# Recommender forward pass: batch-normalised MLPs, embedding gathers, pairwise interactions, sigmoid

A Trainium2 kernel in raw Bass, and a series of changes to it. Each change is traced through the code, then its result is given.

The kernel runs a 2048-row batch through a bottom MLP, 26 embedding gathers, pairwise dot products and a top MLP, with batch normalisation after each layer and a sigmoid at the end. SyncE loads indices and weights and stores the result, while GpSimd gathers embedding rows into three slots over five loop trips of three parts, plus a sixteenth part handled apart. TensorE transposes the gathered rows, forms the dot products and runs the dense layers in PSUM; ScalarE and VectorE copy PSUM out, apply ReLU and keep the normalisation statistics. Layer 1 of each MLP works on activations and weights split into a high and a low part. Hand-overs between engines are ordered by explicit semaphores, whose counts in the loops follow the part, block or chunk number.

## The inputs

The reference program's inputs, by name, type and shape:

~~~text
r_dense_inputs: float32 [2048, 13]
r_sparse_inputs: int32 [2048, 26]
L0_rec_emb_tables: float32 [26, 12500, 64]
L0_rec_bot_W0: float32 [13, 512]
L0_rec_bot_b0: float32 [512]
L0_rec_bot_g0: float32 [512]
L0_rec_bot_beta0: float32 [512]
L0_rec_bot_W1: float32 [512, 256]
L0_rec_bot_b1: float32 [256]
L0_rec_bot_g1: float32 [256]
L0_rec_bot_beta1: float32 [256]
L0_rec_bot_W2: float32 [256, 64]
L0_rec_bot_b2: float32 [64]
L0_rec_bot_g2: float32 [64]
L0_rec_bot_beta2: float32 [64]
L0_rec_top_W0: float32 [415, 512]
L0_rec_top_b0: float32 [512]
L0_rec_top_g0: float32 [512]
L0_rec_top_beta0: float32 [512]
L0_rec_top_W1: float32 [512, 256]
L0_rec_top_b1: float32 [256]
L0_rec_top_g1: float32 [256]
L0_rec_top_beta1: float32 [256]
L0_rec_top_W2: float32 [256, 1]
L0_rec_top_b2: float32 [1]
L0_rec_top_g2: float32 [1]
L0_rec_top_beta2: float32 [1]
~~~

## The kernel

This version passes the check below. Parts that the changes do not touch are left out, as marked.

~~~python
from contextlib import ExitStack
import concourse.bass as bass
from concourse import mybir
F32 = mybir.dt.float32
F32R = mybir.dt.float32r
I32 = mybir.dt.int32
U32 = mybir.dt.uint32
ALU = mybir.AluOpType
ACT = mybir.ActivationFunctionType
P = 128
B = 2048
NF = 26
V = NF + 1
D = 64
VOCAB = 12500
DENSE = 13
H0, H1 = 512, 256
K0, K1 = H0 // P, H1 // P
EPS = 1e-5
QUAD = 32
NQ = P // QUAD
ZC = 7
UNIT = P // 2
PARTS = B // (2 * UNIT)
SLOTS = 3
LOOPS = (PARTS - 1) // SLOTS
LAST = PARTS - 1
LAST_SLOT = LAST % SLOTS
LAST_GROUPS = ((0, 8), (8, 12), (12, 13))
HALF = H0 // 2
TP = NF // 2
GROUP = 4
GROUPS = -(-TP // GROUP)
RX = UNIT // NQ
ZM = NF
CHUNK = 512
CHUNKS = B // CHUNK
CU = CHUNK // UNIT
PW = NF
FIRST_COLS = slice(0, SLOTS * PW)
LATER_COLS = slice(SLOTS * PW, PARTS * PW)
PARAMS = {}
# ... lines 43 to 47 left out
NPARAM = sum(w for _, w in PARAMS.values())
def group_pairs(g):
    return range(g * GROUP, min((g + 1) * GROUP, TP))
def quadrant_columns(q):
    return min(ZC, NF - ZC * q)
def rec_program(nc, idx, table, dense_t, params, identity, bw0, bw1, bw2, tw0x, twx, tw1, out):
    ctx = ExitStack()
    with ctx:
        def sb(name, shape, dt=F32):
            return ctx.enter_context(nc.sbuf_tensor(name, shape, dt))
        def ps(name, shape):
            return ctx.enter_context(nc.psum_tensor(name, shape, F32))
        def sem(name):
            return ctx.enter_context(nc.semaphore(name))
        idx_raw = sb("idx_raw", [P, PARTS * PW], I32)
        idx_neg = sb("idx_neg", [P, PARTS * PW])
        idx_wrapped = sb("idx_wrapped", [P, PARTS * PW])
        idx_clamped = sb("idx_clamped", [P, (PARTS + SLOTS) * PW])
        table_base = sb("table_base", [P, PW], I32)
        stage = sb("stage", [P, SLOTS, PW], U32)
        emb = sb("emb", [P, SLOTS, TP, 2, D])
        emb_last = emb[:, LAST_SLOT, :, :, :].rearrange("p k h d -> p (k h d)").rearrange(
            "p (h k d) -> p h k d", h=2, k=TP)
        TT = sb("TT", [P, 2, UNIT, V])
        Zs = sb("Zs", [P, ZC, 2 * UNIT])
        pre0 = sb("pre0", [P, 2, HALF])
        x_all = sb("x_all", [P, B])
        h0_part = sb("h0_part", [P, K0, 2 * UNIT])
        hidden0 = {"hi": sb("hidden0_hi", [P, K0, B], F32R), "lo": sb("hidden0_lo", [P, K0, B], F32R)}
        hidden1 = sb("hidden1", [P, K1, B])
        dense_sb = hidden1[0:DENSE, 0, :]
        par = sb("par", [P, NPARAM])
        ident = sb("ident", [P, P])
        bw0_sb = sb("bw0_sb", [DENSE, H0])
        w1_sb = {"bot": sb("bw1_sb", [P, K0, H1]), "top": sb("tw1_sb", [P, K0, H1])}
        w1_scaled = {"hi": sb("w1_hi", [P, K0, H1], F32R), "lo": sb("w1_lo", [P, K0, H1], F32R)}
        bw2_sb = sb("bw2_sb", [P, K1, 2 * D])
        w2_scaled = sb("w2_scaled", [P, K1, 2 * D])
        tw0_sb = sb("tw0_sb", [P, ZC, H0])
        twx_sb = sb("twx_sb", [P, H0])
        stats = {("bot", 0): sb("stats_b0", [P, K0, CHUNKS, 6]), ("bot", 1): sb("stats_b1", [P, K1, CHUNKS, 6]),
                 ("bot", 2): sb("stats_b2", [P, 1, CHUNKS, 6]), ("top", 0): sb("stats_t0", [P, K0, LAST, 6]),
                 ("top", 1): sb("stats_t1", [P, K1, CHUNKS, 6])}
        merged = sb("merged", [P, K0, 9])
        norm = {key: sb("norm_%s%d" % key, [P, 10, K0]) for key in
                [(n, l) for n in ("bot", "top") for l in range(3)]}
        moments = {key: sb("moments_%s%d" % key, [P, K0, 2]) for key in stats}
        bias1 = {"bot": sb("bias1_bot", [P, K1]), "top": sb("bias1_top", [P, K1])}
        bias2 = {"bot": sb("bias2_bot", [P, 1]), "top": sb("bias2_top", [P, 1])}
        shift_w1 = sb("shift_w1", [P, H1])
        shift_w2 = sb("shift_w2", [P, K1])
        tw2_rep = sb("tw2_rep", [P, K1, QUAD])
        ones = sb("ones", [P, P])
        idle_operand = sb("idle_operand", [P, CHUNK], mybir.dt.bfloat16)
        eps_col = sb("eps_col", [P, 1])
        mean_of = sb("mean_of", [P, P])
        logits = sb("logits", [P, CHUNK])
        logit_sum = sb("logit_sum", [P, 1])
        neg_mean = sb("neg_mean", [P, 1])
        logit_sq = sb("logit_sq", [P, CHUNK])
        sq_sum = sb("sq_sum", [P, 1])
        prob = sb("prob", [P, CHUNK])
        tr_bank = [ps("tr_bank%d" % k, [P, GROUP * P]) for k in range(2)]
        z_bank = [ps("z_bank%d" % k, [P, 512]) for k in range(2)]
        l0_bank = [ps("l0_bank%d" % k, [P, 512]) for k in range(K0)]
        last_tr_bank = [tr_bank[0], tr_bank[1], z_bank[1]]
        out_bank = [bank[:, :] for bank in l0_bank]
        small = tr_bank[1]
        h0_block = [z_bank[0], z_bank[1]]
        first_idx_loaded = sem("first_idx_loaded")
        idx_loaded = sem("idx_loaded")
        bottom_loaded = sem("bottom_loaded")
        bw1_loaded = sem("bw1_loaded")
        ident_loaded = sem("ident_loaded")
        top_loaded = sem("top_loaded")
        base_ready = sem("base_ready")
        idx_step = sem("idx_step")
        cleared = sem("cleared")
        consts_ready = sem("consts_ready")
        slot_open = sem("slot_open")
        part_started = sem("part_started")
        landed = [[sem("landed%d_%d" % (s, g)) for g in range(GROUPS)] for s in range(SLOTS)]
# ... lines 130 to 136 left out
        z_taken_a = sem("z_taken_a")
        l0_done = sem("l0_done")
        l0_relu = sem("l0_relu")
        top0_stats = sem("top0_stats")
        h0_hi = sem("h0_hi")
        h0_f32 = sem("h0_f32")
        h0_lo = {net: sem("h0_lo_" + net) for net in ("bot", "top")}
        w1_lo = {net: sem("w1_lo_" + net) for net in ("bot", "top")}
        shift_summed = {net: sem("shift_summed_" + net) for net in ("bot", "top")}
        earlier_stats = sem("earlier_stats")
        last_transposed = sem("last_transposed")
        last_tt_v = sem("last_tt_v")
        last_tt_a = sem("last_tt_a")
        last_z_done = sem("last_z_done")
        last_taken_v = sem("last_taken_v")
        last_taken_a = sem("last_taken_a")
        last_l0 = sem("last_l0")
        pre0_a = sem("pre0_a")
        pre0_v = sem("pre0_v")
# ... lines 156 to 180 left out
        def p_col(net, what, layer):
            at, width = PARAMS[net, what, layer]
            return par[:, at:at + width]
        def layer_width(net, layer):
            return PARAMS[net, "b", layer][1]
        def take_z(copy, bank, h, quadrants, x0=0, x1=RX):
            for j in quadrants:
                src = bank[QUAD * j:QUAD * j + V, x0 * ZM:x1 * ZM].rearrange("p (x c) -> p x c", c=ZM)
                for q in range(NQ):
                    w = quadrant_columns(q)
                    dst = Zs[QUAD * q:QUAD * q + V, 0:w, :].rearrange(
                        "p c (h x j) -> p h x j c", h=2, j=NQ)[:, h, x0:x1, j, :]
                    last = copy(dst, src[:, :, ZC * q:ZC * q + w])
            return last
        def last_blocks(g):
            k0, k1 = LAST_GROUPS[g]
            return [(k, min(k + 2, k1)) for k in range(k0, k1, 2)]
        def last_tt(copy, h, g, f):
            nb, n0 = len(last_blocks(g)), 2 * LAST_GROUPS[g][0]
            src = last_tr_bank[g][f * D:(f + 1) * D, 0:nb * P].rearrange("p (j e b) -> p j e b", j=nb, e=2)
            if g == len(LAST_GROUPS) - 1:
                return copy(TT[0:D, h, :, n0:n0 + 2].rearrange("p b e -> p e b"), src[:, 0, :, :])
            dst = TT[0:D, h, :, n0:n0 + 4 * nb].rearrange("p b (j n) -> p j n b", n=4)
            return copy(dst[:, :, 2 * f:2 * f + 2, :], src)
        def upper_copies(n):
            return n - n // len(LAST_GROUPS)
        def last_columns(h):
            return slice(LAST * 2 * UNIT + h * UNIT, LAST * 2 * UNIT + (h + 1) * UNIT)
        def act_copy(dst, src):
            return nc.scalar.activation(dst, src, ACT.Copy)
        block = ctx.enter_context(nc.Block())
        @block.sync
        def _(sp):
            sp.dma_start(idx_raw[:, FIRST_COLS], idx[:, FIRST_COLS]).then_inc(first_idx_loaded, 16)
            sp.dma_start(idx_raw[:, LATER_COLS], idx[:, LATER_COLS]).then_inc(idx_loaded, 16)
            sp.dma_start(dense_sb[:, :], dense_t).then_inc(bottom_loaded, 16)
            sp.dma_start(bw0_sb[:, :], bw0).then_inc(bottom_loaded, 16)
            sp.dma_start(par[:, :], params).then_inc(bottom_loaded, 16)
            sp.dma_start(w1_sb["bot"][:, :, :], bw1.rearrange("(k p) n -> p k n", p=P)).then_inc(bw1_loaded, 16)
            for dup in range(2):
                sp.dma_start(bw2_sb[:, :, dup * D:(dup + 1) * D],
                             bw2.rearrange("(k p) n -> p k n", p=P)).then_inc(bw1_loaded, 16)
            sp.dma_start(ident[:, :], identity).then_inc(ident_loaded, 16)
            sp.dma_start(tw0_sb[:, :, :], tw0x).then_inc(top_loaded, 16)
            sp.dma_start(twx_sb[:, :], twx).then_inc(top_loaded, 16)
            sp.dma_start(w1_sb["top"][:, :, :], tw1.rearrange("(k p) n -> p k n", p=P)).then_inc(top_loaded, 16)
            sp.wait_ge(prob_ready, 1)
            sp.dma_start(out, prob[0:P:QUAD, :]).then_inc(stored, 16)
            sp.wait_ge(stored, 16)
        @block.gpsimd
        def _(pool):
            for e in range(2):
                pool.iota(table_base[e * UNIT:(e + 1) * UNIT, :], pattern=[[2 * VOCAB, TP], [0, 2]],
                          base=e * VOCAB, channel_multiplier=0).then_inc(base_ready, 1)
            with pool.Fori(0, LOOPS) as it:
                for s in range(SLOTS):
                    pool.wait_ge(slot_open, it * SLOTS + (s + 1))
                    pool.sem_inc(part_started, 1)
                    for k in range(TP):
                        for h in range(2):
                            col = 2 * k + h
                            pool.indirect_dma_start(
                                out=emb[:, s, k, h, :], out_offset=None, in_=table,
                                in_offset=bass.IndirectOffsetOnAxis(ap=stage[:, s, col:col + 1], axis=0),
                            ).then_inc(landed[s][k // GROUP], 16)
            pool.wait_ge(slot_open, PARTS)
            pool.sem_inc(part_started, 1)
            for h in range(2):
                for g, (k0, k1) in enumerate(LAST_GROUPS):
                    for k in range(k0, k1):
                        col = 2 * k + h
                        pool.indirect_dma_start(
                            out=emb_last[:, h, k, :], out_offset=None, in_=table,
                            in_offset=bass.IndirectOffsetOnAxis(ap=stage[:, LAST_SLOT, col:col + 1], axis=0),
                        ).then_inc(landed_last[h][g], 16)
            for n, o in enumerate((0, 2, 1, 3)):
                pool.wait_ge(last_hi, n + 1)
                part = slice(LAST * 2 * UNIT, B)
                pool.tensor_tensor(hidden0["lo"][:, o, part], h0_part[:, o, :], hidden0["hi"][:, o, part],
                                   ALU.subtract).then_inc(last_lo, 1)
        @block.tensor
        def _(pe):
            def keep_clock(n, bank):
                for _ in range(n):
                    nc.tensor.matmul(bank[:, :], idle_operand[:, 0:P], idle_operand[:, :], start=True, stop=True)
            def layer_out(net, layer, k):
                if k >= len(out_bank):
                    pe.wait_ge(relu_done[net, layer], k - len(out_bank) + 1)
                return out_bank[k % len(out_bank)]
            def fold_shift(net, weights, layer, width):
                pe.wait_ge(coef_ready[net, layer], 1)
                shift = norm[net, layer][:, 9, :]
                kn = layer_width(net, layer)
                for o in range(width):
                    for k in range(kn):
                        mm = nc.tensor.matmul(small[:, o:o + 1], weights[:, k, o * P:(o + 1) * P],
                                              shift[:, k:k + 1], start=(k == 0), stop=(k == kn - 1))
                mm.then_inc(fold_done[net, layer], 1)
            def layer1(net):
                order = [(0, scaled_v, 1), (2, scaled_a, 1), (1, scaled_v, 2), (3, scaled_a, 2)]
                pe.wait_ge(h0_lo[net], CHUNKS * K0 if net == "bot" else LAST * K0)
                if net == "top":
                    pe.wait_ge(last_lo, K0)
                for ch in range(CHUNKS):
                    if ch == 1:
                        pe.wait_ge(shift_summed[net], K0)
                        for o in range(K1):
                            fold = nc.tensor.matmul(small[:, o:o + 1], shift_w1[:, o * P:(o + 1) * P],
                                                    ones[:, 0:1], start=True, stop=True)
                        fold.then_inc(fold_done[net, 0], 1)
                    for o in range(K1):
                        bank = layer_out(net, 1, ch * K1 + o)
                        for n, (k, scaled, count) in enumerate(order):
                            if ch == 0 and o == 0:
                                pe.wait_ge(scaled[net, 0], count)
                            for part in ("hi", "lo"):
                                nc.tensor.matmul(bank, w1_scaled["hi"][:, k, o * P:(o + 1) * P],
                                                 hidden0[part][:, k, ch * CHUNK:(ch + 1) * CHUNK],
                                                 start=(n == 0 and part == "hi"), stop=False)
                        for n, (k, _, _) in enumerate(order):
                            if ch == 0 and o == 0:
                                pe.wait_ge(w1_lo[net], n + 1)
                            mm = nc.tensor.matmul(bank, w1_scaled["lo"][:, k, o * P:(o + 1) * P],
                                                  hidden0["hi"][:, k, ch * CHUNK:(ch + 1) * CHUNK],
                                                  start=False, stop=(n == K0 - 1))
                        mm.then_inc(mm_done[net, 1], 1)
# ... lines 307 to 312 left out
            pe.wait_ge(bw1_loaded, 48)
            pe.wait_ge(relu_done["bot", 0], CHUNKS * K0)
            layer1("bot")
            pe.wait_ge(bias_ready["bot", 0], 1)
            fold_shift("bot", bw2_sb, 1, 1)
            pe.wait_ge(scaled_v["bot", 1], 1)
            pe.wait_ge(relu_done["bot", 1], CHUNKS * K1)
            for ch in range(CHUNKS):
                bank = layer_out("bot", 2, ch)
# ... lines 322 to 365 left out
            def last_transposes(h, g):
                pe.wait_ge(landed_last[h][g], (LAST_GROUPS[g][1] - LAST_GROUPS[g][0]) * 16)
                for c, (k, k_end) in enumerate(last_blocks(g)):
                    tr = nc.tensor.transpose(last_tr_bank[g][0:(k_end - k) * D, c * P:(c + 1) * P],
                                             emb_last[:, h, k:k_end, :].rearrange("p k d -> p (k d)"),
                                             ident[:, :])
                tr.then_inc(last_transposed, 1)
            def last_z(h):
                pe.wait_ge(last_tt_v, (h + 1) * len(LAST_GROUPS))
                pe.wait_ge(last_tt_a, upper_copies((h + 1) * len(LAST_GROUPS)))
                pe.wait_ge(tt_x_written, PARTS)
                for y in range(2):
                    for x in range(y * RX // 2, (y + 1) * RX // 2):
                        for j in range(NQ):
                            one = TT[0:D, h, x * NQ + j, :]
                            mm = nc.tensor.matmul(z_bank[y][QUAD * j:QUAD * j + V, x * ZM:(x + 1) * ZM],
                                                  one, one[:, 1:V], start=True, stop=True)
                    mm.then_inc(last_z_done, 1)
            def last_layer0(h, t, columns):
                for c in columns:
                    for f in range(2):
                        acc = l0_bank[t][f * UNIT:(f + 1) * UNIT, 0:P]
                        cols = slice(f * HALF + t * P, f * HALF + (t + 1) * P)
                        if c < 0:
                            mm = nc.tensor.matmul(acc, x_all[:, last_columns(h)], twx_sb[:, cols],
                                                  start=True, stop=False)
                        else:
                            mm = nc.tensor.matmul(acc, Zs[:, c, h * UNIT:(h + 1) * UNIT],
                                                  tw0_sb[:, c, cols], start=False, stop=(c == ZC - 1))
                return mm
            def last_back(h, t, copied, relu):
                pe.wait_ge(copied, h + 1)
                if h > 0:
                    pe.wait_ge(relu, h)
                nc.tensor.transpose(l0_bank[2 + t][:, 0:P], pre0[:, h, t * P:(t + 1) * P],
                                    ident[:, :]).then_inc(last_backs, 1)
            def last_layer0_with_back(h):
                pe.wait_ge(last_taken_v, (h + 1) * 2)
                pe.wait_ge(last_taken_a, (h + 1) * 2)
                last_layer0(h, 0, range(-1, ZC)).then_inc(last_l0, 1)
                last_layer0(h, 1, range(-1, 3))
                last_back(h, 0, pre0_a, last_relu_a)
                last_layer0(h, 1, range(3, ZC)).then_inc(last_l0, 1)
# ... lines 409 to 413 left out
            keep_clock(2, tr_bank[1])
            pe.wait_ge(l0_relu, LAST * K0)
            last_layer0_with_back(0)
            last_transposes(1, 1)
# ... lines 418 to 427 left out
            pe.wait_ge(scaled_v["top", 1], 1)
            pe.wait_ge(relu_done["top", 1], CHUNKS * K1)
            for k in range(K1):
                for j in range(CHUNKS):
# ... lines 432 to 450 left out
        def _(act):
            def relu_blocks(net, layer, blocks, dest, bias):
                for n, (o, ch) in enumerate(blocks):
                    act.wait_ge(mm_done[net, layer], n + 1)
                    nc.scalar.activation(dest[:, o, ch * CHUNK:(ch + 1) * CHUNK], out_bank[n % len(out_bank)],
                                         ACT.Relu, bias=bias[:, o:o + 1]).then_inc(relu_done[net, layer], 1)
            def std(net, layer, var, ready, count):
                act.wait_ge(ready, count)
                nc.scalar.activation(norm[net, layer][:, 1, 0:layer_width(net, layer)], var, ACT.Sqrt,
                                     bias=eps_col[:, :]).then_inc(std_ready[net, layer], 1)
            def layer_std(net, layer):
                std(net, layer, moments[net, layer][:, 0:layer_width(net, layer), 1], bn_step[net, layer], 1)
            def layer1(net):
                layer_std(net, 0)
                act.wait_ge(scale_ready[net, 0], 1)
                for k in range(K0 // 2, K0):
                    nc.scalar.activation(w1_scaled["hi"][:, k, :], w1_sb[net][:, k, :], ACT.Copy,
                                         scale=norm[net, 0][:, 8, k:k + 1]).then_inc(scaled_a[net, 0], 1)
                act.wait_ge(bias_ready[net, 0], 1)
                relu_blocks(net, 1, [(o, ch) for ch in range(CHUNKS) for o in range(K1)], hidden1, bias1[net])
            act.wait_ge(bottom_loaded, 48)
            for n in range(CHUNKS * K0):
                ch, o = divmod(n, K0)
                bank, bias = out_bank[n % len(out_bank)], p_col("bot", "b", 0)[:, o:o + 1]
                act.wait_ge(mm_done["bot", 0], n + 1)
                nc.scalar.activation(hidden0["hi"][:, o, ch * CHUNK:(ch + 1) * CHUNK], bank, ACT.Relu,
                                     bias=bias).then_inc(h0_hi, 1)
                if n >= 2:
                    act.wait_ge(h0_lo["bot"], n - 1)
                nc.scalar.activation(h0_block[n % 2][:, :], bank, ACT.Relu,
                                     bias=bias).then_inc(relu_done["bot", 0], 1)
            act.wait_ge(bw1_loaded, 48)
            layer1("bot")
            layer_std("bot", 1)
            act.wait_ge(bias_ready["bot", 1], 1)
            relu_blocks("bot", 2, [(0, ch) for ch in range(CHUNKS)], x_all[:, :].rearrange("p (a b) -> p a b", a=1),
                        bias2["bot"])
            layer_std("bot", 2)
            act.wait_ge(coef_ready["bot", 2], 1)
# ... lines 490 to 492 left out
            act.wait_ge(cleared, 1)
            with act.Fori(0, LOOPS) as it:
                for s in range(SLOTS):
                    i = it * SLOTS + s
                    for h in range(2):
                        half = slice(h * D, (h + 1) * D)
                        last = nc.scalar.activation(TT[half, 0, :, NF:V].rearrange("p b v -> p (b v)"),
                                                    x_all[half, bass.ds(i * (2 * UNIT) + h * UNIT, UNIT)],
                                                    ACT.Copy)
                    last.then_inc(tt_x_written, 1)
                    for h in range(2):
                        act.wait_ge(z_done, i * 2 + (h + 1))
                        take_z(act_copy, z_bank[h], h, (2, 3)).then_inc(z_taken_a, 1)
                    for o in range(K0):
                        act.wait_ge(l0_done, i * K0 + (o + 1))
# ... lines 508 to 512 left out
            for h in range(2):
                last = nc.scalar.activation(TT[0:D, h, :, NF:V].rearrange("p b v -> p (b v)"),
                                            x_all[0:D, last_columns(h)], ACT.Copy)
            last.then_inc(tt_x_written, 1)
            def last_upper(h, g):
                act.wait_ge(last_transposed, h * len(LAST_GROUPS) + g + 1)
                last_tt(act_copy, h, g, 1).then_inc(last_tt_a, 1)
            for h in range(2):
                for g in range(h, len(LAST_GROUPS) - 1):
                    last_upper(h, g)
                for y in range(2):
                    act.wait_ge(last_z_done, h * 2 + y + 1)
                    take_z(act_copy, z_bank[y], h, (2, 3), y * RX // 2, (y + 1) * RX // 2).then_inc(last_taken_a, 1)
                if h == 0:
                    last_upper(1, 0)
# ... lines 528 to 530 left out
                for f in range(2):
                    last = nc.scalar.activation(h0_part[:, 2 * f, h * UNIT:(h + 1) * UNIT],
                                                l0_bank[2][:, f * UNIT:(f + 1) * UNIT], ACT.Relu,
                                                bias=p_col("top", "b", 0)[:, 2 * f:2 * f + 1])
                last.then_inc(last_relu_a, 1)
            for o, relu in ((0, last_relu_a), (2, last_relu_a), (1, last_relu_v), (3, last_relu_v)):
                act.wait_ge(relu, 2)
                nc.scalar.activation(hidden0["hi"][:, o, LAST * 2 * UNIT:B], h0_part[:, o, :],
                                     ACT.Copy).then_inc(last_hi, 1)
            act.wait_ge(top_loaded, 48)
# ... lines 541 to 543 left out
            act.wait_ge(bias_ready["top", 1], 1)
            nc.scalar.activation(logits[:, :], out_bank[0], ACT.Relu, bias=bias2["top"][:, :],
                                 accum_out=logit_sum[:, :]).then_inc(logit_summed, 1)
            act.wait_ge(logit_summed, 1)
            act.wait_ge(mean_ready, 1)
            nc.scalar.activation(logit_sq[:, :], logits[:, :], ACT.Square, bias=neg_mean[:, :],
                                 accum_out=sq_sum[:, :]).then_inc(sq_summed, 1)
            std("top", 2, out_bank[2][:, 0:1], sqmean_done, 1)
            act.wait_ge(coef_ready["top", 2], 1)
            nc.scalar.activation(prob[:, :], logits[:, :], ACT.Sigmoid,
                                 scale=norm["top", 2][:, 8, 0:1],
                                 bias=norm["top", 2][:, 9, 0:1]).then_inc(prob_ready, 1)
        @block.vector
        def _(dve):
            def chain(semaphore, count):
                done = [count]
                def step(ins):
                    done[0] += 1
                    ins.then_inc(semaphore, 1)
                    dve.wait_ge(semaphore, done[0])
                return step
            def block_stats(net, layer, blocks, src):
                for n, (o, ch) in enumerate(blocks):
                    dve.wait_ge(relu_done[net, layer], n + 1)
                    last = nc.vector.bn_stats(stats[net, layer][:, o, ch, :],
                                              src[:, o, ch * CHUNK:(ch + 1) * CHUNK])
                last.then_inc(stats_done[net, layer], 1)
                dve.wait_ge(stats_done[net, layer], 1)
            def scale_of(net, layer, step):
# ... lines 573 to 576 left out
                nc.vector.tensor_tensor(v[:, 3, 0:w], v[:, 2, 0:w], p_col(net, "g", layer), ALU.mult)
                step(nc.vector.tensor_tensor(v[:, 4, 0:w], v[:, 2, 0:w], v[:, 2, 0:w], ALU.mult))
                step(nc.vector.scalar_tensor_tensor(out=v[:, 5, 0:w], in0=v[:, 4, 0:w], scalar=-0.5,
                                                    in1=v[:, 0, 0:w], op0=ALU.mult, op1=ALU.mult))
                nc.vector.scalar_tensor_tensor(out=v[:, 8, 0:w], in0=v[:, 5, 0:w], scalar=1.5, in1=v[:, 3, 0:w],
                                               op0=ALU.add, op1=ALU.mult).then_inc(scale_ready[net, layer], 1)
                dve.wait_ge(scale_ready[net, layer], 1)
            def aggregate(net, layer, blocks):
                for k in blocks:
                    tuples = (merged[:, k, :] if (net, layer) == ("top", 0)
                              else stats[net, layer][:, k, :, :].rearrange("p a b -> p (a b)"))
                    last = nc.vector.bn_aggr(moments[net, layer][:, k, :], tuples)
                return last
            def coefficients(net, layer, scale_weights=None, blocks=None):
                v = norm[net, layer]
                w = layer_width(net, layer)
                step = chain(bn_step[net, layer], 0)
                step(aggregate(net, layer, range(w) if blocks is None else blocks))
                mean, var = moments[net, layer][:, 0:w, 0], moments[net, layer][:, 0:w, 1]
                step(nc.vector.tensor_scalar_add(v[:, 0, 0:w], var, EPS))
                scale_of(net, layer, step)
                if scale_weights:
                    scale_weights()
                step(nc.vector.tensor_tensor(v[:, 7, 0:w], v[:, 8, 0:w], mean, ALU.mult))
                nc.vector.tensor_tensor(v[:, 9, 0:w], p_col(net, "beta", layer), v[:, 7, 0:w],
                                        ALU.subtract).then_inc(coef_ready[net, layer], 1)
            def layer1(net, blocks=None):
                def scale_w1():
                    for k in range(K0 // 2):
                        nc.vector.tensor_scalar_mul(w1_scaled["hi"][:, k, :], w1_sb[net][:, k, :],
                                                    norm[net, 0][:, 8, k:k + 1]).then_inc(scaled_v[net, 0], 1)
                    for k, hi, count in ((0, scaled_v, 1), (2, scaled_a, 1), (1, scaled_v, 2), (3, scaled_a, 2)):
                        dve.wait_ge(hi[net, 0], count)
                        nc.vector.scalar_tensor_tensor(
                            out=w1_scaled["lo"][:, k, :], in0=w1_sb[net][:, k, :], scalar=norm[net, 0][:, 8, k:k + 1],
                            in1=w1_scaled["hi"][:, k, :], op0=ALU.mult, op1=ALU.subtract).then_inc(w1_lo[net], 1)
                coefficients(net, 0, scale_w1, blocks)
                dve.wait_ge(coef_ready[net, 0], 1)
                step = chain(shift_summed[net], 0)
                shift = norm[net, 0][:, 9, :]
                step(nc.vector.tensor_scalar_mul(shift_w1[:, :], w1_sb[net][:, 0, :], shift[:, 0:1]))
                for k in range(1, K0):
                    step(nc.vector.scalar_tensor_tensor(
                        out=shift_w1[:, :], in0=w1_sb[net][:, k, :], scalar=shift[:, k:k + 1],
                        in1=shift_w1[:, :], op0=ALU.mult, op1=ALU.add))
                dve.wait_ge(fold_done[net, 0], 1)
                nc.vector.tensor_tensor(bias1[net][:, :], small[:, 0:K1], p_col(net, "b", 1),
                                        ALU.add).then_inc(bias_ready[net, 0], 1)
                block_stats(net, 1, [(o, ch) for ch in range(CHUNKS) for o in range(K1)], hidden1)
            def make_rows(step, cols):
                step(nc.vector.tensor_scalar(idx_neg[:, cols], idx_raw[:, cols], 0.0, float(VOCAB),
                                             ALU.is_lt, ALU.mult))
                step(nc.vector.tensor_tensor(idx_wrapped[:, cols], idx_raw[:, cols], idx_neg[:, cols], ALU.add))
                step(nc.vector.tensor_scalar(idx_clamped[:, cols], idx_wrapped[:, cols], 0.0, float(VOCAB - 1),
                                             ALU.max, ALU.min))
            def stage_part(s, cols):
                nc.vector.tensor_tensor(stage[:, s, :], idx_clamped[:, cols], table_base[:, :],
                                        ALU.add).then_inc(slot_open, 1)
            dve.wait_ge(first_idx_loaded, 16)
            step = chain(idx_step, 0)
            make_rows(step, FIRST_COLS)
            dve.wait_ge(base_ready, 2)
            for s in range(SLOTS):
                stage_part(s, slice(s * PW, (s + 1) * PW))
            dve.wait_ge(idx_loaded, 16)
            make_rows(step, LATER_COLS)
            nc.vector.memset(Zs[:, :, :], 0.0).then_inc(cleared, 1)
            nc.vector.memset(idx_clamped[:, PARTS * PW:(PARTS + SLOTS) * PW], 0.0).then_inc(consts_ready, 1)
            nc.vector.memset(idle_operand[:, :], 0.0).then_inc(consts_ready, 1)
            nc.vector.memset(ones[:, :], 1.0).then_inc(consts_ready, 1)
            nc.vector.memset(eps_col[:, :], EPS).then_inc(consts_ready, 1)
            nc.vector.memset(mean_of[:, :], 1.0 / (QUAD * B)).then_inc(consts_ready, 1)
            dve.wait_ge(consts_ready, 5)
            dve.wait_ge(bottom_loaded, 48)
            for n in range(CHUNKS * K0):
                ch, o = divmod(n, K0)
                dve.wait_ge(relu_done["bot", 0], n + 1)
                nc.vector.bn_stats(stats["bot", 0][:, o, ch, :], h0_block[n % 2][:, :])
                dve.wait_ge(h0_hi, n + 1)
                cols = slice(ch * CHUNK, (ch + 1) * CHUNK)
                nc.vector.tensor_tensor(hidden0["lo"][:, o, cols], h0_block[n % 2][:, :],
                                        hidden0["hi"][:, o, cols], ALU.subtract).then_inc(h0_lo["bot"], 1)
            dve.wait_ge(h0_lo["bot"], CHUNKS * K0)
            dve.wait_ge(bw1_loaded, 48)
            layer1("bot")
            coefficients("bot", 1)
            for k in range(K1):
                last = nc.vector.tensor_scalar_mul(w2_scaled[:, k, :], bw2_sb[:, k, :], norm["bot", 1][:, 8, k:k + 1])
            last.then_inc(scaled_v["bot", 1], 1)
            dve.wait_ge(fold_done["bot", 1], 1)
            nc.vector.tensor_tensor(bias2["bot"][:, :], small[:, 0:1], p_col("bot", "b", 2),
                                    ALU.add).then_inc(bias_ready["bot", 1], 1)
            block_stats("bot", 2, [(0, ch) for ch in range(CHUNKS)], x_all[:, :].rearrange("p (a b) -> p a b", a=1))
            coefficients("bot", 2)
            dve.wait_ge(cleared, 1)
            with dve.Fori(0, LOOPS) as it:
                for s in range(SLOTS):
                    i = it * SLOTS + s
                    for g in range(GROUPS):
                        n0, w = 2 * group_pairs(g)[0], 2 * len(group_pairs(g))
                        dve.wait_ge(transposed, i * GROUPS + (g + 1))
                        nc.vector.tensor_copy(
                            TT[:, 0, :, n0:n0 + w].rearrange("p b n -> p n b"),
                            tr_bank[g % 2][:, 0:w * UNIT].rearrange("p (n b) -> p n b", n=w),
                        ).then_inc(tt_written, 1)
                    stage_part(s, bass.ds((i + SLOTS) * PW, PW))
                    for h in range(2):
                        dve.wait_ge(z_done, i * 2 + (h + 1))
                        take_z(nc.vector.tensor_copy, z_bank[h], h, (0, 1)).then_inc(z_taken_v, 1)
                    for o in range(K0):
                        dve.wait_ge(l0_relu, i * K0 + (o + 1))
                        nc.vector.bn_stats(stats["top", 0][:, o, bass.ds(i, 1), :].rearrange("p a b -> p (a b)"),
                                           h0_part[:, o, :]).then_inc(top0_stats, 1)
                        part = bass.ds(i * (2 * UNIT), 2 * UNIT)
                        nc.vector.tensor_tensor(hidden0["lo"][:, o, part], h0_part[:, o, :],
                                                hidden0["hi"][:, o, part], ALU.subtract).then_inc(h0_lo["top"], 1)
            def last_stats(o):
                nc.vector.bn_stats(merged[:, o, 3:9], h0_part[:, o, :]).then_inc(top0_stats, 1)
            def last_lower(h, g):
                dve.wait_ge(last_transposed, h * len(LAST_GROUPS) + g + 1)
                last_tt(nc.vector.tensor_copy, h, g, 0).then_inc(last_tt_v, 1)
            def last_take(h):
                for y in range(2):
                    dve.wait_ge(last_z_done, h * 2 + y + 1)
                    take_z(nc.vector.tensor_copy, z_bank[y], h, (0, 1), y * RX // 2,
                           (y + 1) * RX // 2).then_inc(last_taken_v, 1)
            def last_pre0(h):
                dve.wait_ge(last_l0, h * 2 + 2)
                nc.vector.tensor_copy(pre0[:, h, P:HALF], l0_bank[1][:, 0:P]).then_inc(pre0_v, 1)
            def last_relu(h):
                dve.wait_ge(last_backs, h * 2 + 2)
                for f in range(2):
                    o = 2 * f + 1
                    last = nc.vector.tensor_scalar(h0_part[:, o, h * UNIT:(h + 1) * UNIT],
                                                   l0_bank[3][:, f * UNIT:(f + 1) * UNIT],
                                                   p_col("top", "b", 0)[:, o:o + 1], 0.0, ALU.add, ALU.max)
                last.then_inc(last_relu_v, 1)
            for g in range(len(LAST_GROUPS)):
                last_lower(0, g)
            last_take(0)
            last_lower(1, 0)
            dve.wait_ge(top0_stats, LAST * K0)
            nc.vector.memset(merged[:, :, 0:1], float(LAST * 2 * UNIT))
            for o in range(K0):
                last = nc.vector.bn_aggr(merged[:, o, 1:3],
                                         stats["top", 0][:, o, :, :].rearrange("p a b -> p (a b)"))
            last.then_inc(earlier_stats, 1)
            dve.wait_ge(earlier_stats, 1)
            nc.vector.tensor_scalar_mul(merged[:, :, 2:3], merged[:, :, 2:3],
                                        float(LAST * 2 * UNIT)).then_inc(earlier_stats, 1)
            last_pre0(0)
            last_lower(1, 1)
            last_lower(1, 2)
            last_relu(0)
            last_take(1)
            dve.wait_ge(last_relu_a, 2)
            last_stats(0)
            last_stats(2)
            last_pre0(1)
            dve.wait_ge(earlier_stats, 2)
            dve.wait_ge(top0_stats, LAST * K0 + 2)
            aggregate("top", 0, (0, 2))
            last_relu(1)
            dve.wait_ge(last_relu_v, 2)
            last_stats(1)
            last_stats(3)
            dve.wait_ge(top0_stats, PARTS * K0)
            layer1("top", (1, 3))
            def scale_w2():
                for k in range(K1):
                    last = nc.vector.tensor_scalar(tw2_rep[:, k, :], ones[:, 0:QUAD],
                                                   p_col("top", "W", 2)[:, k:k + 1],
                                                   norm["top", 1][:, 8, k:k + 1], ALU.mult, ALU.mult)
                last.then_inc(scaled_v["top", 1], 1)
            coefficients("top", 1, scale_w2)
            dve.wait_ge(coef_ready["top", 1], 1)
# ... lines 753 to 766 left out
def kernel(**inputs):
    import numpy as np
    import concourse.bacc as bacc
    from concourse import mybir as mb
    from concourse.bass_utils import run_bass_kernel_spmd as run
    def get(name):
        return np.ascontiguousarray(inputs[name])
    def columns(vec):
        return vec.reshape(-1, P).T
    dense_t = get("r_dense_inputs").T
    idx = get("r_sparse_inputs").reshape(PARTS, 2, UNIT, TP, 2)
    idx = idx.transpose(4, 2, 0, 3, 1).reshape(P, PARTS * PW)
    params = np.zeros((P, NPARAM), np.float32)
    for (net, what, layer), (at, width) in PARAMS.items():
        vec = get("L0_rec_%s_%s%d" % (net, what, layer)).reshape(-1)
        if vec.size < P:
            vec = np.tile(vec, P // vec.size)
        params[:, at:at + width] = columns(vec)
    w0 = get("L0_rec_top_W0")
    twx = np.zeros((P, H0), np.float32)
    twx[0:D] = w0[0:D]
    tw0x = np.zeros((P, ZC, H0), np.float32)
    for row, (n, m) in enumerate(zip(*np.triu_indices(V, k=1))):
        q, c = divmod(m - 1, ZC)
        tw0x[QUAD * q + n, c] = w0[D + row]
    arrays = {
        "idx": np.ascontiguousarray(idx),
        "table": get("L0_rec_emb_tables").reshape(NF * VOCAB, D),
        "dense_t": np.ascontiguousarray(dense_t),
        "params": params,
        "identity": np.eye(P, dtype=np.float32),
        "bw0": get("L0_rec_bot_W0"), "bw1": get("L0_rec_bot_W1"), "bw2": get("L0_rec_bot_W2"),
        "tw0x": tw0x, "twx": twx, "tw1": get("L0_rec_top_W1"),
    }
    nc = bacc.Bacc("TRN2", target_bir_lowering=False, num_devices=1)
    args = [nc.dram_tensor(k, a.shape, mb.dt.from_np(a.dtype), kind="ExternalInput").ap() for k, a in arrays.items()]
    out = nc.dram_tensor("out", (CHUNKS, CHUNK), mb.dt.float32, kind="ExternalOutput").ap()
# ... lines 804 to 807 left out
~~~

## The check

Each version is built for the chip and then run in the instruction-level simulator with its race detector on. The run must end, and the outputs must be finite and agree with the reference within bounds. A version can fail by a data race (a PSUM bank conflict among them), a semaphore race, a deadlock, NaN or inf, wrong values, a read of memory that it has not written, or a refusal by the build. The simulator fills memory that was never written with NaN and refuses most reads of bytes that still belong to an earlier tile.

## Change 1, to the kernel above

This one passes the check and is taken as given; a later change starts from it.

~~~diff
--- before.py
+++ after.py
@@ -72,7 +72,8 @@
         Zs = sb("Zs", [P, ZC, 2 * UNIT])
         pre0 = sb("pre0", [P, 2, HALF])
         x_all = sb("x_all", [P, B])
-        h0_part = sb("h0_part", [P, K0, 2 * UNIT])
+        h0_block = sb("h0_block", [P, 2, CHUNK])
+        h0_part = h0_block[:, 0, :].rearrange("p (k b) -> p k b", k=K0)
         hidden0 = {"hi": sb("hidden0_hi", [P, K0, B], F32R), "lo": sb("hidden0_lo", [P, K0, B], F32R)}
         hidden1 = sb("hidden1", [P, K1, B])
         dense_sb = hidden1[0:DENSE, 0, :]
~~~

## Change 2, on top of change 1

~~~diff
--- before.py
+++ after.py
@@ -87,9 +87,8 @@
         tw0_sb = sb("tw0_sb", [P, ZC, H0])
         twx_sb = sb("twx_sb", [P, H0])
         stats = {("bot", 0): sb("stats_b0", [P, K0, CHUNKS, 6]), ("bot", 1): sb("stats_b1", [P, K1, CHUNKS, 6]),
-                 ("bot", 2): sb("stats_b2", [P, 1, CHUNKS, 6]), ("top", 0): sb("stats_t0", [P, K0, LAST, 6]),
+                 ("bot", 2): sb("stats_b2", [P, 1, CHUNKS, 6]), ("top", 0): sb("stats_t0", [P, K0, PARTS, 6]),
                  ("top", 1): sb("stats_t1", [P, K1, CHUNKS, 6])}
-        merged = sb("merged", [P, K0, 9])
         norm = {key: sb("norm_%s%d" % key, [P, 10, K0]) for key in
                 [(n, l) for n in ("bot", "top") for l in range(3)]}
         moments = {key: sb("moments_%s%d" % key, [P, K0, 2]) for key in stats}
@@ -107,14 +106,13 @@
         neg_mean = sb("neg_mean", [P, 1])
         logit_sq = sb("logit_sq", [P, CHUNK])
         sq_sum = sb("sq_sum", [P, 1])
-        prob = sb("prob", [P, CHUNK])
+        prob = sb("prob", [P, UNIT, CU])
         tr_bank = [ps("tr_bank%d" % k, [P, GROUP * P]) for k in range(2)]
         z_bank = [ps("z_bank%d" % k, [P, 512]) for k in range(2)]
         l0_bank = [ps("l0_bank%d" % k, [P, 512]) for k in range(K0)]
         last_tr_bank = [tr_bank[0], tr_bank[1], z_bank[1]]
         out_bank = [bank[:, :] for bank in l0_bank]
         small = tr_bank[1]
-        h0_block = [z_bank[0], z_bank[1]]
         first_idx_loaded = sem("first_idx_loaded")
         idx_loaded = sem("idx_loaded")
         bottom_loaded = sem("bottom_loaded")
@@ -478,7 +476,7 @@
                                      bias=bias).then_inc(h0_hi, 1)
                 if n >= 2:
                     act.wait_ge(h0_lo["bot"], n - 1)
-                nc.scalar.activation(h0_block[n % 2][:, :], bank, ACT.Relu,
+                nc.scalar.activation(h0_block[:, n % 2, :], bank, ACT.Relu,
                                      bias=bias).then_inc(relu_done["bot", 0], 1)
             act.wait_ge(bw1_loaded, 48)
             layer1("bot")
@@ -551,7 +549,8 @@
                                  accum_out=sq_sum[:, :]).then_inc(sq_summed, 1)
             std("top", 2, out_bank[2][:, 0:1], sqmean_done, 1)
             act.wait_ge(coef_ready["top", 2], 1)
-            nc.scalar.activation(prob[:, :], logits[:, :], ACT.Sigmoid,
+            nc.scalar.activation(prob[:, :, :].rearrange("p b u -> p u b"),
+                                 logits[:, :].rearrange("p (u b) -> p u b", u=CU), ACT.Sigmoid,
                                  scale=norm["top", 2][:, 8, 0:1],
                                  bias=norm["top", 2][:, 9, 0:1]).then_inc(prob_ready, 1)
         @block.vector
@@ -584,9 +583,8 @@
                 dve.wait_ge(scale_ready[net, layer], 1)
             def aggregate(net, layer, blocks):
                 for k in blocks:
-                    tuples = (merged[:, k, :] if (net, layer) == ("top", 0)
-                              else stats[net, layer][:, k, :, :].rearrange("p a b -> p (a b)"))
-                    last = nc.vector.bn_aggr(moments[net, layer][:, k, :], tuples)
+                    last = nc.vector.bn_aggr(moments[net, layer][:, k, :],
+                                             stats[net, layer][:, k, :, :].rearrange("p a b -> p (a b)"))
                 return last
             def coefficients(net, layer, scale_weights=None, blocks=None):
                 v = norm[net, layer]
@@ -652,10 +650,10 @@
             for n in range(CHUNKS * K0):
                 ch, o = divmod(n, K0)
                 dve.wait_ge(relu_done["bot", 0], n + 1)
-                nc.vector.bn_stats(stats["bot", 0][:, o, ch, :], h0_block[n % 2][:, :])
+                nc.vector.bn_stats(stats["bot", 0][:, o, ch, :], h0_block[:, n % 2, :])
                 dve.wait_ge(h0_hi, n + 1)
                 cols = slice(ch * CHUNK, (ch + 1) * CHUNK)
-                nc.vector.tensor_tensor(hidden0["lo"][:, o, cols], h0_block[n % 2][:, :],
+                nc.vector.tensor_tensor(hidden0["lo"][:, o, cols], h0_block[:, n % 2, :],
                                         hidden0["hi"][:, o, cols], ALU.subtract).then_inc(h0_lo["bot"], 1)
             dve.wait_ge(h0_lo["bot"], CHUNKS * K0)
             dve.wait_ge(bw1_loaded, 48)
@@ -692,7 +690,7 @@
                         nc.vector.tensor_tensor(hidden0["lo"][:, o, part], h0_part[:, o, :],
                                                 hidden0["hi"][:, o, part], ALU.subtract).then_inc(h0_lo["top"], 1)
             def last_stats(o):
-                nc.vector.bn_stats(merged[:, o, 3:9], h0_part[:, o, :]).then_inc(top0_stats, 1)
+                nc.vector.bn_stats(stats["top", 0][:, o, LAST, :], h0_part[:, o, :]).then_inc(top0_stats, 1)
             def last_lower(h, g):
                 dve.wait_ge(last_transposed, h * len(LAST_GROUPS) + g + 1)
                 last_tt(nc.vector.tensor_copy, h, g, 0).then_inc(last_tt_v, 1)
@@ -716,15 +714,6 @@
                 last_lower(0, g)
             last_take(0)
             last_lower(1, 0)
-            dve.wait_ge(top0_stats, LAST * K0)
-            nc.vector.memset(merged[:, :, 0:1], float(LAST * 2 * UNIT))
-            for o in range(K0):
-                last = nc.vector.bn_aggr(merged[:, o, 1:3],
-                                         stats["top", 0][:, o, :, :].rearrange("p a b -> p (a b)"))
-            last.then_inc(earlier_stats, 1)
-            dve.wait_ge(earlier_stats, 1)
-            nc.vector.tensor_scalar_mul(merged[:, :, 2:3], merged[:, :, 2:3],
-                                        float(LAST * 2 * UNIT)).then_inc(earlier_stats, 1)
             last_pre0(0)
             last_lower(1, 1)
             last_lower(1, 2)
@@ -734,7 +723,6 @@
             last_stats(0)
             last_stats(2)
             last_pre0(1)
-            dve.wait_ge(earlier_stats, 2)
             dve.wait_ge(top0_stats, LAST * K0 + 2)
             aggregate("top", 0, (0, 2))
             last_relu(1)
@@ -774,9 +762,9 @@
         return np.ascontiguousarray(inputs[name])
     def columns(vec):
         return vec.reshape(-1, P).T
-    dense_t = get("r_dense_inputs").T
-    idx = get("r_sparse_inputs").reshape(PARTS, 2, UNIT, TP, 2)
-    idx = idx.transpose(4, 2, 0, 3, 1).reshape(P, PARTS * PW)
+    dense_t = get("r_dense_inputs").reshape(CHUNKS, UNIT, CU, DENSE).transpose(3, 0, 2, 1).reshape(DENSE, B)
+    idx = get("r_sparse_inputs").reshape(CHUNKS, UNIT, CU // 2, 2, TP, 2)
+    idx = idx.transpose(5, 1, 0, 2, 4, 3).reshape(P, PARTS * PW)
     params = np.zeros((P, NPARAM), np.float32)
     for (net, what, layer), (at, width) in PARAMS.items():
         vec = get("L0_rec_%s_%s%d" % (net, what, layer)).reshape(-1)
~~~

This change moves the bottom layer 0 blocks to SBUF, aggregates all top layer 0 statistics at once without merged, and reorders the batch on the host and in prob. Two things are to be checked: whether the host order of dense_t and idx is undone by prob and its store, and whether h0_block[:, 0, :] is free of bottom reads before h0_part is written.

`dense_t` is reshaped to (4, 64, 8, 13) and transposed, so row 512j + 8b + u becomes column 512j + 64u + b. In `idx`, with u = 2p + h, part 4j + p, half h and lane b name that same column. The Sigmoid reads `logits` as (u, b) and writes element 8b + u of `prob`. `prob[0:P:QUAD, :]` then supplies four partitions of 64 * 8 = 512 contiguous values for the four rows of `out`, so every row returns to its number.

VectorE reads slot 0 in `bn_stats` and in the subtraction behind it on a queue that the Trainium skill's PSUM page calls strict FIFO. All sixteen subtractions are awaited by `dve.wait_ge(h0_lo["bot"], CHUNKS * K0)`. Only later does it issue `coefficients("bot", 2)`, and ScalarE waits `act.wait_ge(coef_ready["bot", 2], 1)` before its part loop, so slot 0 is free.

For the statistics, the loop fills tuples 0 to 14 with 60 increments and `last_stats` fills tuple 15. The waits for 62 and 64 put blocks 0, 2 and then 1, 3 before their aggregation.

Verdict: it passes the check.

Result: the version passed the check.

## Change 3, to the kernel above

~~~diff
--- before.py
+++ after.py
@@ -715,15 +715,6 @@
                 last_lower(0, g)
             last_take(0)
             last_lower(1, 0)
-            dve.wait_ge(top0_stats, LAST * K0)
-            nc.vector.memset(merged[:, :, 0:1], float(LAST * 2 * UNIT))
-            for o in range(K0):
-                last = nc.vector.bn_aggr(merged[:, o, 1:3],
-                                         stats["top", 0][:, o, :, :].rearrange("p a b -> p (a b)"))
-            last.then_inc(earlier_stats, 1)
-            dve.wait_ge(earlier_stats, 1)
-            nc.vector.tensor_scalar_mul(merged[:, :, 2:3], merged[:, :, 2:3],
-                                        float(LAST * 2 * UNIT)).then_inc(earlier_stats, 1)
             last_pre0(0)
             last_lower(1, 1)
             last_lower(1, 2)
@@ -733,7 +724,6 @@
             last_stats(0)
             last_stats(2)
             last_pre0(1)
-            dve.wait_ge(earlier_stats, 2)
             dve.wait_ge(top0_stats, LAST * K0 + 2)
             aggregate("top", 0, (0, 2))
             last_relu(1)
@@ -773,9 +763,9 @@
         return np.ascontiguousarray(inputs[name])
     def columns(vec):
         return vec.reshape(-1, P).T
-    dense_t = get("r_dense_inputs").T
-    idx = get("r_sparse_inputs").reshape(PARTS, 2, UNIT, TP, 2)
-    idx = idx.transpose(4, 2, 0, 3, 1).reshape(P, PARTS * PW)
+    dense_t = get("r_dense_inputs").reshape(CHUNKS, UNIT, CU, DENSE).transpose(3, 0, 2, 1).reshape(DENSE, B)
+    idx = get("r_sparse_inputs").reshape(CHUNKS, UNIT, CU // 2, 2, TP, 2)
+    idx = idx.transpose(5, 1, 0, 2, 4, 3).reshape(P, PARTS * PW)
     params = np.zeros((P, NPARAM), np.float32)
     for (net, what, layer), (at, width) in PARAMS.items():
         vec = get("L0_rec_%s_%s%d" % (net, what, layer)).reshape(-1)
~~~

This change removes the vector code that combines the earlier top layer 0 statistics into merged, with its waits, and reorders the batch in dense_t and idx. Two things are to be checked: whether every element of merged that aggregate reads for top layer 0 has been written, and whether the columns of prob reach out in the reference's batch order.

`merged` is [P, K0, 9], and for top layer 0 `aggregate` passes all nine elements, `merged[:, k, :]`, to `bn_aggr`. The deleted lines wrote element 0 with the count, elements 1 and 2 by `bn_aggr(merged[:, o, 1:3], ...)`, and then scaled element 2. What still writes is `nc.vector.bn_stats(merged[:, o, 3:9], h0_part[:, o, :])`, six of the nine.

`dve.wait_ge(top0_stats, LAST * K0 + 2)` is satisfied: 60 increments come from the loop and two from `last_stats(0)` and `last_stats(2)`. Of `merged`, it orders elements 3 to 8 only. `aggregate("top", 0, (0, 2))` then reads block 0 with elements 0, 1 and 2 never written. No printed line gives them a value, and the first fifteen parts' statistics are missing.

The batch order is a second fault. Row 512j + 8b + u now sits in column 512j + 64u + b, while the Sigmoid writes `prob[:, :]` and the store takes it in column order. That fault would show when outputs are compared after the end; the unwritten elements of `merged` are read first, while the kernel executes.

Verdict: it reads memory that it has not written, or goes out of bounds.

Result: the version read memory that it had not written, or went out of bounds.

~~~text
RuntimeError: Attempt to read data for sbuf tensor merged (id: 37) accessed memory that's partially uninitialized
~~~

## Change 4, to the kernel above

~~~diff
--- before.py
+++ after.py
@@ -733,7 +733,6 @@
             last_stats(0)
             last_stats(2)
             last_pre0(1)
-            dve.wait_ge(earlier_stats, 2)
             dve.wait_ge(top0_stats, LAST * K0 + 2)
             aggregate("top", 0, (0, 2))
             last_relu(1)
@@ -773,9 +772,9 @@
         return np.ascontiguousarray(inputs[name])
     def columns(vec):
         return vec.reshape(-1, P).T
-    dense_t = get("r_dense_inputs").T
-    idx = get("r_sparse_inputs").reshape(PARTS, 2, UNIT, TP, 2)
-    idx = idx.transpose(4, 2, 0, 3, 1).reshape(P, PARTS * PW)
+    dense_t = get("r_dense_inputs").reshape(CHUNKS, UNIT, CU, DENSE).transpose(3, 0, 2, 1).reshape(DENSE, B)
+    idx = get("r_sparse_inputs").reshape(CHUNKS, UNIT, CU // 2, 2, TP, 2)
+    idx = idx.transpose(5, 1, 0, 2, 4, 3).reshape(P, PARTS * PW)
     params = np.zeros((P, NPARAM), np.float32)
     for (net, what, layer), (at, width) in PARAMS.items():
         vec = get("L0_rec_%s_%s%d" % (net, what, layer)).reshape(-1)
~~~

This change removes the vector engine's wait for earlier_stats to reach 2 before the aggregate of blocks 0 and 2, and reorders the batch in dense_t and idx. Two things are to be checked: whether the remaining wait on top0_stats orders the scaling of merged[:, :, 2:3] before aggregate reads it, and whether prob reaches out in the reference's batch order.

The scaling of `merged[:, :, 2:3]` and the aggregation are both VectorE instructions. Between them VectorE issues `last_pre0(0)`, two `last_lower` copies, `last_relu(0)`, `last_take(1)`, `last_stats(0)`, `last_stats(2)` and `last_pre0(1)`. The wait for LAST * K0 + 2 = 62 needs the completions of both `last_stats`, issued after the scaling on an in-order queue. The Trainium skill's VectorE page adds that one intervening instruction removes a stale same-engine read. The scaled element is therefore in place, and the first place holds.

The host now puts row 512j + 8b + u in column 512j + 64u + b, in `dense_t` and `idx` alike. The Sigmoid still writes `prob[:, :]` from `logits[:, :]`, and `sp.dma_start(out, prob[0:P:QUAD, :])` stores column c of a chunk at position c. The kernel above agrees with the reference when column c holds row c, so that path keeps column order.

Row 1 (j = 0, b = 0, u = 1) now lands at position 64. Positions agree only where 8b + u = 64u + b, that is b = 9u: eight rows per chunk, 32 of 2048. The other 2016 probabilities stand at wrong rows.

Verdict: it gives wrong values.

Result: the version gave wrong values.

~~~text
output 0 (2048, 1): relative error 5.212e-01 (under 2e-2 is asked for); farthest at (1079, 0): 0.34284842014312744 for 0.9919061660766602
~~~
